# A change to a kernel

A Trainium2 kernel in raw Bass. Each change is traced through the code before it is run; then its result is given, and at the end why.

## The inputs

From the reference program:

~~~python
kernel_name = 'mk_gnn_preln_d2_gnn_r8_20d13c'
~~~

The reference program's inputs, by name, type and shape:

~~~text
x: float32 [1250, 512]
src: int32 [20000]
dst: int32 [20000]
L0_gnn_norm1_g: float32 [512]
L0_gnn_norm1_b: float32 [512]
L0_gnn_norm2_g: float32 [512]
L0_gnn_norm2_b: float32 [512]
L0_gnn_W_conv: float32 [512, 512]
L0_gnn_b_conv: float32 [512]
L0_gnn_Wq: float32 [512, 512]
L0_gnn_Wk: float32 [512, 512]
L0_gnn_Wv: float32 [512, 512]
L0_gnn_Wo: float32 [512, 512]
L0_gnn_proj: float32 [256, 64]
L1_gnn_eps: float32 []
L1_gnn_W1: float32 [512, 1024]
L1_gnn_b1: float32 [1024]
L1_gnn_g1: float32 [1024]
L1_gnn_be1: float32 [1024]
L1_gnn_W2: float32 [1024, 512]
L1_gnn_b2: float32 [512]
L1_gnn_g2: float32 [512]
L1_gnn_be2: float32 [512]
~~~

## The kernel

This version passes the check below. Parts that the changes do not touch are left out, as marked.

~~~python
from contextlib import ExitStack
import concourse.bass as bass
from concourse import mybir
F32 = mybir.dt.float32
F32R = mybir.dt.float32r
F16 = mybir.dt.float16
F8 = mybir.dt.float8e4
I32 = mybir.dt.int32
U8 = mybir.dt.uint8
ALU = mybir.AluOpType
ACT = mybir.ActivationFunctionType
AX = mybir.AxisListType
P = 128
KIB = 1024
N, D, HID, E = 1250, 512, 1024, 20000
HEADS, DH, M, MAXN = 8, 64, 256, 256
LN_EPS = BN_EPS = 1e-5
KEPS = 1e-6
T = 10
L = N // T
FB = D // P
HB = HID // P
# ... lines 23 to 36 left out
COLS = [(0, 450), (450, 400), (850, 400)]
NC = len(COLS)
# ... lines 39 to 45 left out
PARAMS = [("n1g", FB), ("n1b", FB), ("n2g", FB), ("n2b", FB), ("bc", FB),
          ("b1", HB), ("g1", HB), ("be1", HB), ("b2", FB), ("g2", FB), ("be2", FB)]
NPAR = sum(n for _, n in PARAMS)
PAR0 = {}
for _n, _k in PARAMS:
    PAR0[_n] = sum(k for _, k in PARAMS[:len(PAR0)])
SLOTS = [s.split() for s in (
    "hT0 hT1 hT2 K0 RG K1", "hT3 hT4 PT Q0", "hT5 hT6 N1 Q1", "hT7 hT8 N0 hT9 UK0", "FR P", "UQ0 V0", "MX0 V1", "QT0",
    "G0 UK1", "KV0 UQ1 R0 G1", "O0 R1 G2", "G3 R2 MX1", "QT1 R3 G4", "KV1 UK2 R4 G5", "O1 UQ2 R5 G6", "R6 G7",
# ... lines 55 to 61 stand in the diff
LAST_IN_1 = max(t for t in range(NW) if COUNT_BANK[t])
assert len(SLOTS) == NW + 1
LAST = "A31 F2 D2 A02 A12 A22 A32".split()
A1_FIRST = [(f, c) for f in (0, 1) for c in range(NC)]
A1_REST = [(f, c) for c in range(NC) for f in (2, 3)]
PAIR_BANKS = {f"UK{g}": (2, 3) for g in range(4)} | {f"{u}{g}": (4, 5) for g in range(4) for u in ("UQ", "QT")}
LONE_BANKS = {name: bank for bank, names in enumerate((
    "", "G1 G3 G5 G7 G9 A00 A20 A01 A21", "K0 N1 D1 TA0", "K1 F1 TA1", "PT Q1 WO0", "RG Q0 N0 WO1",
    "hT0 hT2 hT4 hT6 hT8 P MX0 MX1 MX2 MX3 KV0 KV1 KV2 KV3 O0 O1 O2 O3",
    "hT1 hT3 hT5 hT7 hT9 FR V0 V1 G0 G2 G4 G6 G8 D0 A10 A30 A11"))
# ... lines 72 to 74 left out
def plan_banks():
    place, used = {}, [0] * 8
    def take(name, bank):
        place[name] = (bank, used[bank])
        used[bank] += 1
    take("codes", 2)
    take("ranges", 3)
    for slot in SLOTS:
        for name in slot:
            if name in PAIR_BANKS:
                for bank in PAIR_BANKS[name]:
                    take(f"{name}.{bank % 2}", bank)
            elif name in LONE_BANKS:
                take(name, LONE_BANKS[name])
    for name, bank in zip(LAST, LAST_BANKS):
        take(name, bank)
# ... lines 91 to 93 left out
    take("x1", 7)
# ... lines 95 to 101 left out
    for b in range(HB):
        for c in range(NC):
# ... lines 104 to 112 left out
    for j, bank in enumerate(END_BANKS):
# ... lines 114 to 117 left out
OUT_TILES = [(0, 4), (4, 8), (8, 10)]
# ... lines 119 to 124 left out
PLACE = plan_banks()
class Own:
    def __init__(self, eng, sem):
        self.eng, self.sem, self.n = eng, sem, 0
    def mark(self, ins):
        self.n += 1
        ins.then_inc(self.sem, 1)
        return self.n
    def after(self, n):
        self.eng.wait_ge(self.sem, n)
    def step(self, ins):
        self.after(self.mark(ins))
def gnn_kernel(nc, x, src, dst, params, eps, w_conv, wq, wk, wv, wo, proj, w1, w2, out):
    with ExitStack() as ctx:
        sems = {}
        def sem(name):
            if name not in sems:
                sems[name] = ctx.enter_context(nc.semaphore(name))
            return sems[name]
        def place(name, shape, dt, kib):
            pad = nc.sbuf_tensor(name + "_at", [P, int(kib * KIB)], U8)
            pad.__enter__()
            it = nc.sbuf_tensor(name, shape, dt)
            t = it.__enter__()
            it.__exit__(None, None, None)
            pad.__exit__(None, None, None)
            return t
# ... lines 152 to 185 left out
        mv_f = place("mv_f", [P, HB, 2], F32, 86.84375)
        mv_row = place("mv_row", [L, T, 2], F32, 86.90625)
        bn_tmp = place("bn_tmp", [P, 2, HB], F32, 87)
        bn_s = place("bn_s", [P, HB], F32, 87.09375)
# ... lines 190 to 192 left out
        ln_s = place("ln_s", [L, T], F32, 87.25)
        ln_b = place("ln_b", [L, T], F32, 87.3125)
# ... lines 195 to 204 left out
        hh = place("hh", [L, T, D], F16, 45)
        hl = place("hl", [L, T, D], F16, 55)
        hT = place("hT", [P, FB, N], F32, 65)
        ring = place("ring", [CH, 2, G, CODES], F16, 112.75)
        S = place("S", [CH, 2, P, G], F16, 128.5)
# ... lines 210 to 215 left out
        attn = place("attn", [P, 2, D], F32, 174.25)
        attnT = place("attnT", [P, FB, MAXN], F32, 178.25)
        HR = T
        hring = place("hring", [L, HR, D], F32, 182.25)
        x_in = [place(f"x_in{n}", [L, 2, D], F32, at) for n, at in enumerate((45, 49, 53, 57, 61))]
# ... lines 221 to 227 left out
        qfT = place("qfT", [P, 2, 2, MAXN], F32, 194.25)
# ... lines 229 to 238 left out
        wC = place("wC", [P, FB, D], F32, 92)
        hn_hi = place("hn_hi", [P, 2, FB, L], F16, 132.5)
        hn_lo = place("hn_lo", [P, 2, FB, L], F16, 134.46875)
        wC_hi = place("wC_hi", [P, FB, D], F16, 100)
        wC_lo = place("wC_lo", [P, FB, D], F16, 104)
# ... lines 244 to 248 left out
        x1 = place("x1", [L, T, D], F32, 154)
# ... lines 250 to 252 left out
        sq1 = place("sq1", [P, 2, HID], F32, 138)
        w2_s = [place(f"w2_s{half}", [P, HB // 2, D], F32, at) for half, at in enumerate((112.75, 120.75))]
        w2_hi = place("w2_hi", [P, HB, D], F16, 198.25)
        w2_lo = place("w2_lo", [P, HB, D], F16, 190.25)
        sq2 = place("sq2", [P, HB // 2, D], F32, 198.25)
        ssq_w, mean_w, scale_w, undo_w = ([place(f"{kind}_w{layer}", [P, 2], F32, 85 + 0.0625 * k + 0.015625 * layer)
                                          for layer in range(2)]
# ... lines 260 to 265 stand in the diff
        ur = place("ur", [P, 2, N], F32, 74.8125)
        orr = place("orr", [P, 2, N], F32, 28)
        banks = [ctx.enter_context(nc.psum_tensor(f"bank{i}", [P, 512], F32)) for i in range(8)]
        full = [sem(f"full{i}") for i in range(8)]
        free = [sem(f"free{i}") for i in range(8)]
        def open_group(eng, name):
            bank, turn = PLACE[name]
            if turn:
                eng.wait_ge(free[bank], turn)
            return banks[bank]
        def close_group(ins, name):
            ins.then_inc(full[PLACE[name][0]], 1)
        def read_group(eng, name):
            bank, turn = PLACE[name]
            eng.wait_ge(full[bank], turn + 1)
            return banks[bank]
        def free_group(ins, name):
            ins.then_inc(free[PLACE[name][0]], 1)
# ... lines 284 to 290 left out
        def pcol(name, k=0, n=1):
            return par[:, PAR0[name] + k:PAR0[name] + k + n]
# ... lines 293 to 303 left out
        def store(eng, f, j, r):
            t0, t1 = out_tiles(f)[j]
            eng.dma_start(out_t[r, t0:t1, f * P:(f + 1) * P], x1[r, t0:t1, f * P:(f + 1) * P])\
# ... lines 307 to 310 left out
        def _(sp):
# ... lines 312 to 324 left out
            sp.wait_ge(full[PLACE["K1"][0]], PLACE["K1"][1] + 1)
            sp.dma_start(wB[:], w_t(wv)).then_inc(sem("d_wB"), 16)
            sp.wait_ge(full[PLACE["Q1"][0]], PLACE["Q1"][1] + 1)
            sp.dma_start(wA[:], w_t(wo)).then_inc(sem("d_wA"), 16)
            sp.wait_ge(full[PLACE["V1"][0]], PLACE["V1"][1] + 1)
            sp.dma_start(w1_s[1][:], w_t(w1)[:, 2:4, :]).then_inc(sem("d_w11"), 16)
            sp.wait_ge(sem("s_wcl"), 1)
            sp.wait_ge(full[PLACE["G0"][0]], PLACE["G0"][1] + 1)
# ... lines 333 to 336 left out
            sp.wait_ge(full[PLACE["WO1"][0]], PLACE["WO1"][1] + 1)
# ... lines 338 to 342 left out
            for f in range(FB):
                for n, j in enumerate(out_order(f)):
                    sp.wait_ge(sem("s_out"), 3 * f + n + 1)
# ... lines 346 to 349 left out
        def _(pool):
# ... lines 351 to 382 left out
            def row_scales(i, n, done):
                s, b = ln_s[:, i:i + n], ln_b[:, i:i + n]
                own.step(pool.tensor_tensor(s, ln_tmp[:, 0, i:i + n], minus_half[0:L, 0:n], ALU.pow))
                pool.tensor_tensor(b, ln_tmp[:, 1, i:i + n], s, ALU.mult).then_inc(done, 1)
            def inverse_root(k, done):
                pool.tensor_tensor(bn_tmp[:, 1, k:k + 1], var_eps[:, k:k + 1], minus_half[:, 0:1], ALU.pow).then_inc(done, 1)
            def batch_scales(k, n, g, b, done):
# ... lines 390 to 393 left out
                pool.tensor_tensor(t, b, bn_tmp[:, 0, k:k + n], ALU.subtract).then_inc(done, 1)
# ... lines 395 to 401 left out
            batch_scales(0, FB, pcol("n1g", 0, FB), pcol("n1b", 0, FB), sem("s_bn1"))
            pool.wait_ge(sem("s_bn1"), 1)
            factor = wscale[:, 0:1].broadcast_to([P, FB])
            pool.tensor_tensor(bn_0[:, 0, :], bn_s[:, 0:FB], factor, ALU.mult).then_inc(sem("s_bn0"), 1)
            pool.tensor_tensor(bn_0[:, 1, :], bn_t[:, 0:FB], factor, ALU.mult).then_inc(sem("s_bn0"), 1)
# ... lines 407 to 411 left out
            for f in range(FB - 1):
                pool.wait_ge(sem("s_mv2"), f + 1)
                batch_scales(f, 1, pcol("n2g", f), pcol("n2b", f), sem("s_bn2"))
            pool.wait_ge(sem("s_mv2"), FB)
            inverse_root(FB - 1, sem("s_root2"))
            def add_rows(i):
                pool.wait_ge(sem("s_hb"), i + 1)
                pool.wait_ge(sem("s_hhb"), i + 1)
                pool.tensor_tensor(x1[:, i, :], x1[:, i, :], hring1[:, i % 3, :], ALU.add).then_inc(sem("s_x1h"), 1)
            for i in range(T):
                pool.wait_ge(sem("s_mvb"), i + 1)
                row_scales(i, 1, sem("s_rsb"))
# ... lines 424 to 428 left out
            def low_agg1(order):
                nonlocal n
                for f, ci in order:
                    c0, w = COLS[ci]
                    pool.wait_ge(sem("s_agh1"), n + 1)
                    pool.tensor_tensor(agg_lo[:, f, c0:c0 + w], aggf[:, n % 4, 0:w],
                                       agg_hi[:, f, c0:c0 + w], ALU.subtract)\
# ... lines 436 to 439 left out
            def low_z(b):
                pool.wait_ge(sem("s_ah"), b + 1)
                pool.tensor_tensor(a_lo[:, b, :], zr[:, b % 2, :], a_hi[:, b, :], ALU.subtract)\
                    .then_inc(sem("s_al"), 1)
            for b in range(HB):
                pool.wait_ge(sem("s_mvz"), b + 1)
                batch_scales(b, 1, pcol("g1", b), pcol("be1", b), sem("s_bnz"))
                if b < HB - 1:
                    low_z(b)
            for f in range(FB - 1):
                pool.wait_ge(sem("s_mvu"), f + 1)
                batch_scales(f, 1, pcol("g2", f), pcol("be2", f), sem("s_bnu"))
            pool.wait_ge(sem("s_mvu"), FB)
            inverse_root(FB - 1, sem("s_rootu"))
        @block.scalar
        def _(act):
            act.wait_ge(sem("s_const"), NCONST)
            act.activation(neg_id[:], ident[:], ACT.Copy, scale=-1.0).then_inc(sem("s_negid"), 1)
            act.dma_start(par_r[:], params).then_inc(sem("d_par"), 16)
            for a in range(2):
                act.dma_start(proj_d[:, :, a * DH:(a + 1) * DH], proj.rearrange("(a p) d -> p a d", p=P))\
                   .then_inc(sem("d_par"), 16)
            act.dma_start(eps_col[:], eps.broadcast_to([P, 1])).then_inc(sem("d_par"), 16)
# ... lines 463 to 471 stand in the diff
                act.activation(hring[:, i % HR, :], x_tile(i), ACT.Relu,
                               bias=ln_b[:, i:i + 1], scale=ln_s[:, i:i + 1]).then_inc(sem("s_h"), 1)
            SCALE = float(DH) ** -0.25
            def attention(name):
                if name[:2] == "hT":
                    rows_T(int(name[2]))
                elif name == "PT":
                    ps = read_group(act, name)
                    copy(projT[:], ps[:, 0:M])
                    free_group(copy(par[:], ps[:, M:M + NPAR]), name)
                elif name[0] == "N":
                    ps = read_group(act, name)
                    free_group(copy(dg[:, int(name[1]), :], ps[0:HEADS, 0:MAXN]), name)
                elif name[0] == "V":
                    nt = int(name[1])
                    act.wait_ge(sem("s_vones"), 1)
                    ps = read_group(act, name)
                    free_group(copy(vaug[:, nt, :, 0:DH], ps[:].rearrange("p (h d) -> p h d", h=HEADS)), name)
                elif name in ("Q0", "Q1", "K0", "K1"):
                    a, f = "QK".index(name[0]), 2 * int(name[1])
                    ps = read_group(act, name)[:].rearrange("p (f n) -> p f n", f=2)
                    copy(tqk[:, a, f:f + 2, :], ps, SCALE).then_inc(sem("s_tqk"), 1)
                    free_group(act.activation(sq[:, a, f:f + 2, :], ps, ACT.Square, scale=SCALE), name)
                elif name[:2] == "MX":
                    g = int(name[2])
                    act.wait_ge(sem("s_nbk"), g + 1)
                    if g == 0:
                        act.wait_ge(full[PLACE["hT9"][0]], PLACE["hT9"][1] + 1)
                    if g >= 2:
                        act.wait_ge(full[PLACE[f"KV{g - 2}"][0]], PLACE[f"KV{g - 2}"][1] + 1)
                    for j, h in enumerate(heads_of(name)):
                        ps = read_group(act, f"UK{g}.{j}")
                        act.activation(kf[:, h % 4, 0, :], ps[:, 0:M], ACT.Exp, bias=nbk[:, h, 0:1])
                        act.activation(kf[:, h % 4, 1, :], ps[:, M:], ACT.Exp, bias=nbk[:, h, 1:2])\
                           .then_inc(sem("s_ek"), 1)
                    for j, h in enumerate(heads_of(name)):
                        act.wait_ge(sem("s_ek"), h + 1)
                        act.sem_inc(free[PLACE[f"UK{g}.{j}"][0]], 1)
                        act.activation(kf[:, h % 4], kf[:, h % 4], ACT.Identity, bias=keps[:, 0:1], scale=1.0 / 16)\
                           .then_inc(sem("s_kf"), 1)
                elif name[:2] == "UQ":
                    g = int(name[2])
                    if g:
                        act.wait_ge(full[PLACE[f"QT{g - 1}.1"][0]], PLACE[f"QT{g - 1}.1"][1] + 1)
                    else:
                        act.wait_ge(full[PLACE["hT5"][0]], PLACE["hT5"][1] + 1)
                    for j, h in enumerate(heads_of(name)):
# ... lines 519 to 524 left out
                        act.sem_inc(free[PLACE[f"UQ{g}.{j}"][0]], 1)
# ... lines 526 to 530 left out
                elif name[:2] == "QT":
                    g = int(name[2])
                    if g:
                        act.wait_ge(full[PLACE[f"O{g - 1}"][0]], PLACE[f"O{g - 1}"][1] + 1)
                    for j in range(2):
                        ps = read_group(act, f"{name}.{j}")
                        free_group(act.activation(qfT[:, j], ps[:].rearrange("p (m n) -> p m n", m=2), ACT.Identity,
                                                  bias=keps[:, 0:1], scale=1.0 / 16), f"{name}.{j}")
# ... lines 539 to 543 left out
            def normed(i):
# ... lines 545 to 547 left out
                if i == 2:
                    act.wait_ge(full[PLACE["G0"][0]], PLACE["G0"][1] + 1)
# ... lines 550 to 552 left out
                act.wait_ge(free[PLACE[f"hT{i}"][0]], PLACE[f"hT{i}"][1] + 1)
                for f in range(FB):
                    ins = act.activation(hn[:, i % 2, f, :], hT[:, f, i * L:(i + 1) * L], ACT.Identity,
                                         bias=b[:, f:f + 1], scale=s[:, f:f + 1])
# ... lines 557 to 560 left out
            def conv_weights_high():
                act.wait_ge(sem("s_wscale"), 1)
                act.activation(wC_hi[:], wC[:], ACT.Identity, scale=wscale[:, 0:1]).then_inc(sem("s_wch"), 1)
# ... lines 564 to 570 left out
            def weight_mean(layer):
                name = f"F{layer + 1}"
                ps = read_group(act, name)
                copy(mean_w[layer][:, 0:1], ps[:, 0:1], 1.0 / (D * HID)).then_inc(sem(f"s_mean_w{layer}"), 1)
                act.wait_ge(sem(f"s_mean_w{layer}"), 1)
                act.sem_inc(free[PLACE[name][0]], 1)
# ... lines 577 to 581 left out
            def conv_high(i):
                ps = read_group(act, f"G{i}")
                copy(hh[:, i, :], ps[0:L, :]).then_inc(sem("s_gh"), 1)
# ... lines 585 to 611 left out
            for t in range(len(SLOTS)):
# ... lines 613 to 617 left out
                for name in [n for n in SLOTS[t] if not late(n)] if t else ():
                    if name == "FR":
                        ps = read_group(act, name)
                        copy(wcol[:, 0:1], ps[:, 0:1], 1.0 / D).then_inc(sem("s_fr"), 1)
                        act.wait_ge(sem("s_fr"), 1)
                        act.sem_inc(free[PLACE[name][0]], 1)
# ... lines 624 to 640 left out
                if t < NW:
                    act.wait_ge(sem("s_win"), t + 1)
                    copy(at_of(AT, t), counts_of(t)).then_inc(sem("s_at"), 1)
                if "FR" in SLOTS[t]:
                    conv_weights_high()
                if t in SQ1_AT:
                    if t == SQ1_AT[0]:
                        act.wait_ge(full[PLACE["UQ3.1"][0]], PLACE["UQ3.1"][1] + 1)
# ... lines 649 to 655 left out
            act.wait_ge(full[PLACE["O3"][0]], PLACE["O3"][1] + 1)
# ... lines 657 to 661 left out
            for f in range(FB):
                act.wait_ge(sem("s_bn2"), f + 1)
                for y0, y1 in ([(0, N)], [(0, N)], [(0, L), (L, N)], Y_PIECES[1:])[f]:
                    y = hT[:, f, y0:y1]
                    act.activation(y, y, ACT.Identity, bias=bn_t[:, f:f + 1], scale=bn_s[:, f:f + 1])\
                       .then_inc(sem("s_yna"), 1)
            def rows_T1(i):
                ps = read_group(act, f"g{i}")
                if i == 0:
                    act.wait_ge(sem("s_agg_terms"), 1)
                free_group(act.activation(hT[:, :, i * L:(i + 1) * L],
                                          ps[:, 0:FB * L].rearrange("p (f l) -> p f l", f=FB),
                                          ACT.Identity, scale=agg_terms[:, 3:4]), f"g{i}")
            for i in range(T):
                act.wait_ge(sem("s_rsb"), i + 1)
                if i >= 3:
# ... lines 678 to 687 stand in the diff
            n = 0
            def high_agg1(order):
                nonlocal n
                for f, ci in order:
                    c0, w = COLS[ci]
                    act.wait_ge(sem("s_agf1"), n + 1)
                    copy(agg_hi[:, f, c0:c0 + w], aggf[:, n % 4, 0:w]).then_inc(sem("s_agh1"), 1)
# ... lines 695 to 697 left out
            def z_out(b, ci):
# ... lines 699 to 701 left out
                ps = read_group(act, f"Z{b}{ci}")
                if b == ci == 0:
                    act.wait_ge(sem("s_undo"), 1)
                ins = act.activation(zr[:, b % 2, c0:c0 + w], ps[:, 0:w], ACT.Identity, bias=pcol("b1", b),
                                     scale=undo_w[0][:, 0:1])
                free_group(ins, f"Z{b}{ci}")
            def z_norm(b):
                act.wait_ge(sem("s_bnz"), b + 1)
                for c0, w in [(0, N)] if b < HB - 1 else COLS:
                    z = zr[:, b % 2, c0:c0 + w]
                    act.activation(z, z, ACT.Relu, bias=bn_t[:, b:b + 1], scale=bn_s[:, b:b + 1])\
# ... lines 713 to 720 left out
            def u_out(f, ci):
                c0, w = COLS[ci]
                ps = read_group(act, f"U{f}{ci}")
                if f == FB - 1:
                    act.wait_ge(sem("s_end_stats"), ci + 1)
                ins = act.activation(ur[:, f % 2, c0:c0 + w], ps[:, 0:w], ACT.Identity, bias=pcol("b2", f),
                                     scale=undo_w[1][:, 0:1])
                free_group(ins, f"U{f}{ci}")
            def u_norm(f):
                act.wait_ge(sem("s_bnu"), f + 1)
                if f >= 2:
                    act.wait_ge(full[PLACE[f"out{f - 2}2"][0]], PLACE[f"out{f - 2}2"][1] + 1)
                if f == FB - 1:
                    for ci in range(NC):
                        bank, turn = PLACE[f"U{f}{ci}"]
                        act.wait_ge(free[bank], turn + 1)
                for j, (t0, t1) in enumerate(out_tiles(f)):
                    if f == FB - 1 and j in END_DVE:
                        continue
                    act.activation(orr[:, f % 2, t0 * L:t1 * L], ur[:, f % 2, t0 * L:t1 * L], ACT.Relu,
                                   bias=bn_t[:, f:f + 1], scale=bn_s[:, f:f + 1])\
# ... lines 742 to 749 left out
            for n, j in enumerate(END_ORDER):
                act.wait_ge(sem("s_out"), 3 * (FB - 1) + n + 1)
                store(act, FB - 1, j, ROWS[1])
        @block.vector
        def _(dve):
            own = Own(dve, sem("own_dve"))
# ... lines 756 to 786 left out
            dve.wait_ge(free[PLACE["ranges"][0]], PLACE["ranges"][1] + 1)
# ... lines 788 to 795 left out
            dve.sem_inc(sem("s_halves"), 1)
            dve.tensor_tensor(rng_f[:, 3:4], rng_f[:, 2:3], rng_f[:, 1:2], ALU.subtract).then_inc(sem("s_span"), 1)
            def window_rows():
                ps = read_group(dve, "RG")
                own.step(dve.tensor_copy(win_p[:], ps[0:NW, 0:4]))
                dve.sem_inc(free[PLACE["RG"][0]], 1)
# ... lines 802 to 807 left out
                dve.sem_inc(sem("s_ranges"), 1)
# ... lines 809 to 814 left out
            dve.wait_ge(free[PLACE["codes"][0]], PLACE["codes"][1] + 1)
            n_raw = [0]
            def attention(name):
                if name == "P":
# ... lines 819 to 821 left out
                    dve.wait_ge(free[PLACE[name][0]], PLACE[name][1] + 1)
                elif name[:2] == "UK":
# ... lines 824 to 827 left out
                    dve.sem_inc(sem("s_kmax"), 1)
                elif name[:2] == "MX":
# ... lines 830 to 833 left out
                    dve.sem_inc(free[PLACE[name][0]], 1)
                    dve.scalar_tensor_tensor(nbk[:, 2 * g:2 * g + 2, :], diag[:, 1, 2 * g:2 * g + 2, :], -1.0,
                                             kmaxall[:, 2 * g:2 * g + 2].unsqueeze(2).broadcast_to([P, 2, 2]),
                                             ALU.mult, ALU.subtract).then_inc(sem("s_nbk"), 1)
                elif name[:2] == "UQ":
                    for j, h in enumerate(heads_of(name)):
                        ps = read_group(dve, f"{name}.{j}")
                        own.step(dve.tensor_reduce(qmax[:, h, :], ps[:].rearrange("p (n m) -> p n m", n=2), AX.X, ALU.max))
                        dve.scalar_tensor_tensor(nbq[:, h, :], diag[:, 0, h, :], -1.0, qmax[:, h, :],
                                                 ALU.mult, ALU.subtract).then_inc(sem("s_nbq"), 1)
# ... lines 844 to 854 left out
                elif name[0] == "D":
# ... lines 856 to 860 left out
                    else:
                        dve.wait_ge(free[PLACE[name][0]], PLACE[name][1] + 1)
# ... lines 863 to 865 left out
                    if name in LAST:
                        dve.sem_inc(free[PLACE[name][0]], 1)
                elif name[:2] == "WO":
# ... lines 869 to 877 left out
                    dve.sem_inc(free[PLACE[name][0]], 1)
            n_deg = [0]
            def weight_low(layer, half):
# ... lines 881 to 884 left out
                dve.scalar_tensor_tensor(lo[:, ks, :], raw_w[half][:], scale_w[layer][:, 0:1], hi[:, ks, :],
                                         ALU.mult, ALU.subtract).then_inc(sem(f"s_w{layer + 1}l"), 1)
            def aggregate_terms():
# ... lines 888 to 894 left out
                dve.sem_inc(sem("s_agg_terms"), 1)
            def undo_terms():
# ... lines 897 to 902 left out
                dve.sem_inc(sem("s_undo"), 1)
            def feature_stats(f, ci, ap):
                return dve.bn_stats(st_f[:, f, ci, :], ap)
            def tile_stats(i):
                dve.wait_ge(free[PLACE[f"hT{i}"][0]], PLACE[f"hT{i}"][1] + 1)
                for f in range(FB):
                    own.mark(dve.bn_stats(st_1[:, f, i, :], hT[:, f, i * L:(i + 1) * L]))
            def normed_parts(i):
                dve.wait_ge(sem("s_hn"), i + 1)
                if i >= 3:
                    dve.wait_ge(full[PLACE[f"G{i - 2}"][0]], PLACE[f"G{i - 2}"][1] + 1)
                own.step(dve.tensor_copy(hn_hi[:, i % 2], hn[:, i % 2]))
                dve.tensor_tensor(hn_lo[:, i % 2], hn[:, i % 2], hn_hi[:, i % 2], ALU.subtract).then_inc(sem("s_hns"), 1)
# ... lines 916 to 929 left out
            def low_counts(t):
# ... lines 931 to 936 left out
                with dve.Else():
                    dve.wait_ge(sem("s_win"), t + 1)
                    dve.sem_inc(sem(f"s_lo{t % 2}"), 1)
# ... lines 940 to 967 left out
            def mean_rows(name):
# ... lines 969 to 975 left out
                if name in RAW:
                    dve.wait_ge(free[PLACE[name][0]], PLACE[name][1] + 1)
# ... lines 978 to 980 left out
                else:
                    ps = read_group(dve, name)
                    free_group(dve.tensor_tensor(tmp, ps[:, 0:w], rdb[:, c0:c0 + w], ALU.mult), name)
                    dve.wait_ge(free[PLACE[name][0]], PLACE[name][1] + 1)
# ... lines 985 to 1017 left out
            for t in range(NW):
# ... lines 1019 to 1030 left out
                for name in SLOTS[t - 1] if t else ():
                    if name[:2] == "hT":
                        tile_stats(int(name[2]))
                        if name == f"hT{T - 1}":
                            own.after(own.n)
                            for f in range(FB):
                                own.mark(dve.bn_aggr(mv_f[:, f, :], st_1[:, f].rearrange("p c s -> p (c s)")))
                            own.after(own.n)
                            feature_terms(0, FB).then_inc(sem("s_mv1"), 1)
                if t == SPLIT_AT:
                    dve.wait_ge(sem("s_wch"), 1)
                    dve.scalar_tensor_tensor(wC_lo[:], wC[:], wscale[:, 0:1], wC_hi[:], ALU.mult, ALU.subtract)\
# ... lines 1043 to 1046 left out
                    piece(name)
                    if name == "O3":
                        weight_low(0, 0)
            low_counts(NW - 1)
            weight_low(0, 1)
            aggregate_terms()
# ... lines 1053 to 1068 stand in the diff
                dve.tensor_tensor(hl[:, i, :], hring1[:, i % 3, :], hh[:, i, :], ALU.subtract)\
                   .then_inc(sem("s_hlb"), 1)
            for i in range(T):
                if i % 5 == 0:
                    dve.wait_ge(sem(f"d_x1{i // 5}"), 32)
                ps = read_group(dve, f"x{i}")
                ins = dve.tensor_tensor(x1[:, i, :], ps[0:L, :], x1[:, i, :], ALU.add)
                free_group(ins, f"x{i}")
                dve.wait_ge(free[PLACE[f"x{i}"][0]], PLACE[f"x{i}"][1] + 1)
# ... lines 1078 to 1084 stand in the diff
            own.after(own.n)
            for k, (f, ci) in enumerate(A1_FIRST + A1_REST):
                c0, w = COLS[ci]
                if k == 0:
                    dve.wait_ge(free[7], PLACE["g9"][1] + 1)
                ps = read_group(dve, f"B{f}{ci}")
                if k >= 4:
                    dve.wait_ge(sem("s_agl1"), k - 3)
                ins = dve.scalar_tensor_tensor(aggf[:, k % 4, 0:w], ps[:, 0:w], agg_terms[:, 1:2],
                                               hT[:, f, c0:c0 + w], ALU.mult, ALU.add).then_inc(sem("s_agf1"), 1)
                dve.wait_ge(sem("s_agf1"), k + 1)
                dve.sem_inc(free[PLACE[f"B{f}{ci}"][0]], 1)
            def z_stats(b, ci):
                c0, w = COLS[ci]
                bank, turn = PLACE[f"Z{b}{ci}"]
                dve.wait_ge(free[bank], turn + 1)
                own.mark(feature_stats(b, ci, zr[:, b % 2, c0:c0 + w]))
# ... lines 1102 to 1104 left out
            for b in range(HB):
# ... lines 1106 to 1112 left out
                own.after(own.n)
                own.step(feature_moments(b))
                feature_terms(b, 1).then_inc(sem("s_mvz"), 1)
            for ci, (c0, w) in enumerate(COLS):
# ... lines 1117 to 1119 left out
                dve.tensor_tensor(a_lo[:, HB - 1, c0:c0 + w], z, hi, ALU.subtract)\
                   .then_inc(sem("s_al_last"), 1)
            dve.wait_ge(sem("s_x1h"), T)
            def out_add(f, pieces):
                for j in pieces:
                    t0, t1 = out_tiles(f)[j]
                    ps = read_group(dve, f"out{f}{j}")
                    o = x1[:, t0:t1, f * P:(f + 1) * P]
                    u = ps[0:L, 0:(t1 - t0) * P].rearrange("p (t d) -> p t d", d=P)
                    ins = dve.scalar_tensor_tensor(o, u, 0.0, o, ALU.max, ALU.add)
                    if f == FB - 1:
                        ins.then_inc(sem("s_out"), 1)
                        continue
# ... lines 1133 to 1138 stand in the diff
                    bank, turn = PLACE[f"U{f}{ci}"]
                    if f < FB - 1:
                        dve.wait_ge(free[bank], turn + 1)
                        own.mark(feature_stats(f, ci, ur[:, f % 2, c0:c0 + w]))
                    else:
                        ps = read_group(dve, f"U{f}{ci}")[:, 0:w]
                        feature_stats(f, ci, ps).then_inc(sem("s_end_stats"), 1)
                    if f and ci and (f, ci) != (FB - 1, NC - 1):
                        out_add(f - 1, ((0, 1), (2,))[ci - 1])
                own.after(own.n)
                if f == FB - 1:
                    dve.wait_ge(sem("s_end_stats"), NC)
                own.step(feature_moments(f))
                if f < FB - 1:
                    feature_terms(f, 1).then_inc(sem("s_mvu"), 1)
                else:
                    dve.tensor_scalar(var_eps[:, f:f + 1], mv_f[:, f, 1:2], undo_w[1][:, 1:2], BN_EPS, ALU.mult, ALU.add)\
# ... lines 1156 to 1172 stand in the diff
            def mm(o, l, r, start, stop):
                return pe.matmul(o, l, r, start=start, stop=stop, skip_group_check=True)
            def keep_busy(n, ps):
                for _ in range(n):
                    mm(ps[:, 0:COLS[0][1]], ones16[:], ones16[:, 0:1].broadcast_to([P, COLS[0][1]]), True, True)
            pe.wait_ge(sem("s_ones"), 1)
            keep_busy(SPARE["start"], banks[0])
# ... lines 1180 to 1194 left out
            keep_busy(SPARE["ranges"], banks[0])
            def turn_rows(i, rows, slots, h_done, name):
                pe.wait_ge(sem(h_done), i + 1)
                ps = open_group(pe, name)
                for f in range(FB):
                    ins = pe.transpose(ps[:, f * L:(f + 1) * L], rows[:, i % slots, f * P:(f + 1) * P], ident[0:L, 0:L])
                close_group(ins, name)
# ... lines 1202 to 1209 left out
            def aggregate(kind, blocks, ci):
                c0, w = COLS[ci]
                groups = []
                for f in blocks:
                    ps, fs = open_group(pe, f"{kind}{f}{ci}"), slice(f * P, (f + 1) * P)
                    groups.append((ps[:, 0:w],
                                   [(h[:, k, fs], AT[:, k, c0:c0 + w]) for k in range(T) for h in (hh, hl)],
# ... lines 1217 to 1220 left out
            def released(name):
                bank, turn = PLACE[name]
                pe.wait_ge(free[bank], turn + 1)
# ... lines 1224 to 1226 left out
            def attention(name):
# ... lines 1228 to 1268 left out
                if name[0] == "R":
# ... lines 1270 to 1273 left out
                    mm(banks[PLACE[f"G{i}"][0]][0:L, :], neg_id[0:L, 0:L], hh[:, i, :], False, True)\
# ... lines 1275 to 1280 left out
                        pe.wait_ge(sem("s_at"), windows)
                        low_done(windows)
                        released("G9")
                    aggregate("A", (f,), ci)
                    return
                if name[:2] == "hT":
# ... lines 1287 to 1294 stand in the diff
                    ps = open_group(pe, name)
                    for a in range(2):
                        pe.transpose(ps[:, a * P:(a + 1) * P], proj_d[:, a, :], ident[:])
                    ins = pe.transpose(ps[:, M:M + NPAR], par_r[:], ident[0:NPAR, 0:NPAR])
                elif name[0] == "V":
                    nt = int(name[1])
                    pe.wait_ge(sem("d_wB"), 32)
                    ps = open_group(pe, name)
                    for k in range(FB):
                        ins = mm(ps[:], hT[:, k, nt * P:(nt + 1) * P], wB[:, k, :], k == 0, k == FB - 1)
                elif name in ("Q0", "Q1", "K0", "K1"):
# ... lines 1306 to 1308 left out
                    for j in range(2):
                        f = 2 * int(name[1]) + j
                        for k in range(FB):
                            ins = mm(ps[:, j * MAXN:(j + 1) * MAXN], w[:, k, f * P:(f + 1) * P], hT[:, k, 0:MAXN],
                                     k == 0, k == FB - 1)
                elif name[0] == "D":
# ... lines 1315 to 1324 left out
                elif name[0] == "N":
# ... lines 1326 to 1329 left out
                    for f in range(FB):
                        ins = mm(ps[0:HEADS, 0:MAXN], head_sel[:, f, :], sq[:, a, f, :], f == 0, f == FB - 1)
                elif name == "P":
# ... lines 1333 to 1432 left out
            for t in range(NW):
# ... lines 1434 to 1462 left out
                with pe.Else():
                    pe.sem_inc(sem("s_grp"), 1)
# ... lines 1465 to 1468 left out
            def agg1_rows(k):
                pe.wait_ge(sem("s_hlb"), k + 1)
                for f, ci in A1_FIRST:
                    c0, w = COLS[ci]
                    name = f"B{f}{ci}"
                    ps = open_group(pe, name) if k == 0 else banks[PLACE[name][0]]
                    fs = slice(f * P, (f + 1) * P)
                    mm(ps[:, 0:w], hh[:, k, fs], AT[:, k, c0:c0 + w], k == 0, False)
                    ins = mm(ps[:, 0:w], hl[:, k, fs], AT[:, k, c0:c0 + w], False, k == T - 1)
                    if k == T - 1:
                        close_group(ins, name)
            def agg1_extra():
                pe.wait_ge(sem("s_hlb"), T)
                with pe.If_lt(big_r, most_r):
                    for f, ci in A1_FIRST:
                        c0, w = COLS[ci]
                        fs = slice(f * P, (f + 1) * P)
                        for k in range(T):
                            for h in (hh, hl):
# ... lines 1488 to 1495 left out
            keep_busy(14, spare)
            for i in range(T):
                ps = open_group(pe, f"x{i}")
                for f in range(FB):
                    y_done(i, f)
                    ins = pe.transpose(ps[0:L, f * P:(f + 1) * P], hT[:, f, i * L:(i + 1) * L], ident[:])
# ... lines 1502 to 1508 stand in the diff
                turn_rows(i, hring1, 3, "s_hb", f"g{i}")
                if i == T - 1:
                    agg1_extra()
                agg1_rows(i)
            for ci in range(NC):
                aggregate("B", (2, 3), ci)
            pe.wait_ge(sem("s_w1l"), 2)
            for b in range(HB):
                for ci in range(NC):
# ... lines 1518 to 1525 left out
            def out_rows(f, pieces):
                for j in pieces:
                    t0, t1 = out_tiles(f)[j]
# ... lines 1529 to 1533 left out
                    for i in range(t0, t1):
                        ins = pe.transpose(ps[0:L, (i - t0) * P:(i - t0 + 1) * P],
                                           orr[:, f % 2, i * L:(i + 1) * L], ident[:])
                    close_group(ins, f"out{f}{j}")
            for f in range(FB):
                fs = slice(f * P, (f + 1) * P)
                if f == 0:
                    pe.wait_ge(sem("s_w2l"), 2)
                    for k in range(HB):
                        for ci in range(NC):
# ... lines 1544 to 1548 left out
                            ps = open_group(pe, f"U{f}{ci}") if k == 0 else banks[PLACE[f"U{f}{ci}"][0]]
# ... lines 1550 to 1588 left out
~~~

## The check

Each version is built for the chip and then run in the instruction-level simulator with its race detector on. The run must end, and the outputs must be finite and agree with the reference within bounds. A version can fail by a data race, a semaphore race, a deadlock, NaN or inf, wrong values, a read of memory that it has not written, or a refusal by the build. The simulator fills memory that was never written with NaN and refuses most reads of bytes that still belong to an earlier tile.

## Change 1, to the kernel above

~~~diff
--- before.py
+++ after.py
@@ -55,7 +55,7 @@
     "MX2 R7 G8", "QT2 R8 G9", "KV2 UK3 R9 D0", "O2 UQ3 A00", "A10", "MX3 A20", "QT3 A30 F1", "KV3 D1 A01",
     "O3 A11", "TA0 TA1 A21 WO0 WO1")]
 SQ_AT, SPLIT_AT, H_AT = 2, 6, 6
-SPARE = {"start": 20, "ranges": 5, "hT0": 3, "hT1": 3, "hT2": 4}
+SPARE = {"start": 20, "ranges": 5, "hT0": 3, "hT1": 3, "hT2": 2}
 LONE_FROM = 8
 COUNT_BANK = [t % 2 if t < LONE_FROM else 0 for t in range(NW)]
 COUNT_PREV = [max((u for u in range(t) if COUNT_BANK[u] == COUNT_BANK[t]), default=None) for t in range(NW)]
@@ -260,6 +260,7 @@
                                          for k, kind in enumerate(("ssq", "mean", "scale", "undo")))
         agg_terms = place("agg_terms", [P, 4], F32, 85.25)
         hring1 = place("hring1", [L, 3, D], F32, 146)
+        first_row = place("first_row", [L, D], F32, 152)
         a_hi = place("a_hi", [P, HB, N], F16, 8)
         a_lo = place("a_lo", [P, HB, N], F16, 45)
         zr = place("zr", [P, 2, N], F32, 65)
@@ -463,9 +464,11 @@
             def copy(o, i, scale=1.0):
                 return act.activation(o, i, ACT.Copy, scale=scale)
             def rows_T(i):
-                ps = read_group(act, f"hT{i}")
-                free_group(copy(hT[:, :, i * L:(i + 1) * L],
-                                ps[:, 0:FB * L].rearrange("p (f l) -> p f l", f=FB)), f"hT{i}")
+                ps = read_group(act, f"hT{i}")[:, 0:FB * L].rearrange("p (f l) -> p f l", f=FB)
+                first = MAXN - i * L if i == MAXN // L else 0
+                if first:
+                    copy(hT[:, :, i * L:MAXN], ps[:, :, 0:first]).then_inc(sem("s_first_rows"), 1)
+                free_group(copy(hT[:, :, i * L + first:(i + 1) * L], ps[:, :, first:]), f"hT{i}")
             def rows(i):
                 act.wait_ge(sem(f"d_x{i // 2}"), 32)
                 act.wait_ge(sem("s_rs"), i + 1)
@@ -678,10 +681,10 @@
                     act.wait_ge(sem("s_x1h"), i - 2)
                     act.wait_ge(sem("s_hlb"), i - 2)
                     act.wait_ge(full[7], PLACE[f"g{i - 3}"][1] + 1)
-                act.activation(hring1[:, i % 3, :], x1[:, i, :], ACT.Relu,
-                               bias=ln_b[:, i:i + 1], scale=ln_s[:, i:i + 1]).then_inc(sem("s_hb"), 1)
-                act.activation(hh[:, i, :], x1[:, i, :], ACT.Relu,
-                               bias=ln_b[:, i:i + 1], scale=ln_s[:, i:i + 1]).then_inc(sem("s_hhb"), 1)
+                parts = [(hring1[:, i % 3, :], "s_hb"), (hh[:, i, :], "s_hhb")]
+                for o, done in parts if i else parts[::-1]:
+                    act.activation(o, x1[:, i, :], ACT.Relu, bias=ln_b[:, i:i + 1], scale=ln_s[:, i:i + 1])\
+                       .then_inc(sem(done), 1)
                 if i:
                     rows_T1(i - 1)
             rows_T1(T - 1)
@@ -1053,16 +1056,24 @@
             for name in SLOTS[NW] + LAST:
                 piece(name)
             def last_scales(k, g, b, root, done, meanwhile=lambda: None):
-                own.mark(dve.scalar_tensor_tensor(bn_tmp[:, 0, k:k + 1], mv_f[:, k, 0:1], -1.0, g, ALU.mult, ALU.mult))
+                shift = own.mark(dve.scalar_tensor_tensor(bn_tmp[:, 0, k:k + 1], mv_f[:, k, 0:1], -1.0, g,
+                                                          ALU.mult, ALU.mult))
                 meanwhile()
+                own.after(shift)
                 dve.wait_ge(root, 1)
-                own.step(dve.tensor_tensor(bn_s[:, k:k + 1], bn_tmp[:, 1, k:k + 1], g, ALU.mult))
+                own.mark(dve.tensor_tensor(bn_s[:, k:k + 1], bn_tmp[:, 1, k:k + 1], g, ALU.mult))
                 own.step(dve.scalar_tensor_tensor(bn_t[:, k:k + 1], bn_tmp[:, 1, k:k + 1], bn_tmp[:, 0, k:k + 1], b,
                                                   ALU.mult, ALU.add))
                 dve.sem_inc(done, 1)
             k, y = FB - 1, hT[:, FB - 1, 0:L]
             last_scales(k, pcol("n2g", k), pcol("n2b", k), sem("s_root2"), sem("s_bn2"))
             dve.tensor_scalar(y, y, bn_s[:, k:k + 1], bn_t[:, k:k + 1], ALU.mult, ALU.add).then_inc(sem("s_ynd"), 1)
+            def first_low():
+                dve.wait_ge(sem("s_rsb"), 1)
+                own.step(dve.tensor_scalar(first_row[:], x1[:, 0, :], ln_s[:, 0:1], ln_b[:, 0:1], ALU.mult, ALU.add))
+                dve.wait_ge(sem("s_hhb"), 1)
+                dve.scalar_tensor_tensor(hl[:, 0, :], first_row[:], 0.0, hh[:, 0, :], ALU.max, ALU.subtract)\
+                   .then_inc(sem("s_hlb"), 1)
             def low_rows(i):
                 dve.wait_ge(sem("s_hb"), i + 1)
                 dve.wait_ge(sem("s_hhb"), i + 1)
@@ -1078,7 +1089,9 @@
                 own.step(dve.bn_stats(st_row[:, i % 2, :], x1[:, i, :]))
                 own.step(dve.bn_aggr(mv_row[:, i, :], st_row[:, i % 2, :]))
                 row_terms(i).then_inc(sem("s_mvb"), 1)
-                if i:
+                if i == 1:
+                    first_low()
+                elif i:
                     low_rows(i - 1)
             low_rows(T - 1)
             undo_terms()
@@ -1133,6 +1146,17 @@
                     own.step(ins)
                     dve.sem_inc(free[PLACE[f"out{f}{j}"][0]], 1)
                     dve.sem_inc(sem("s_out"), 1)
+            def during_root():
+                f = FB - 2
+                t0, t1 = OUT_TILES[2]
+                ps = read_group(dve, f"out{f}2")
+                o = x1[:, t0:t1, f * P:(f + 1) * P]
+                u = ps[0:L, 0:(t1 - t0) * P].rearrange("p (t d) -> p t d", d=P)
+                free_group(dve.scalar_tensor_tensor(o, u, 0.0, o, ALU.max, ALU.add), f"out{f}2")
+                dve.wait_ge(full[PLACE[f"out{f - 1}2"][0]], PLACE[f"out{f - 1}2"][1] + 1)
+                for ci in range(NC):
+                    bank, turn = PLACE[f"U{FB - 1}{ci}"]
+                    dve.wait_ge(free[bank], turn + 1)
             for f in range(FB):
                 for ci in range(NC):
                     c0, w = COLS[ci]
@@ -1156,17 +1180,14 @@
                        .then_inc(sem("s_mvu"), 1)
                     own.step(dve.tensor_scalar(mv_f[:, f, 0:1], mv_f[:, f, 0:1], undo_w[1][:, 0:1], pcol("b2", f),
                                                ALU.mult, ALU.add))
-                    last_scales(f, pcol("g2", f), pcol("be2", f), sem("s_rootu"), sem("s_bnu"),
-                                lambda: out_add(f - 1, (2,)))
+                    last_scales(f, pcol("g2", f), pcol("be2", f), sem("s_rootu"), sem("s_bnu"), during_root)
             f = FB - 1
-            dve.wait_ge(full[PLACE[f"out{f - 2}2"][0]], PLACE[f"out{f - 2}2"][1] + 1)
-            for ci in range(NC):
-                bank, turn = PLACE[f"U{f}{ci}"]
-                dve.wait_ge(free[bank], turn + 1)
             for j in END_DVE:
                 t0, t1 = END_TILES[j]
                 dve.tensor_scalar(orr[:, f % 2, t0 * L:t1 * L], ur[:, f % 2, t0 * L:t1 * L], bn_s[:, f:f + 1],
                                   bn_t[:, f:f + 1], ALU.mult, ALU.add).then_inc(sem(f"s_e{j}"), 1)
+            dve.wait_ge(free[PLACE[f"out{f - 1}2"][0]], PLACE[f"out{f - 1}2"][1] + 1)
+            dve.sem_inc(sem("s_out"), 1)
             out_add(f, END_ORDER)
         @block.tensor
         def _(pe):
@@ -1287,8 +1308,9 @@
                     turn_rows(int(name[2]), hring, HR, "s_h", name)
                     return
                 if name[0] in "VQK" and name[:2] not in ("KV", "QT") and not hT_ready[0]:
-                    for i in range(3):
+                    for i in range(2):
                         released(f"hT{i}")
+                    pe.wait_ge(sem("s_first_rows"), 1)
                     hT_ready[0] = True
                 if name == "PT":
                     pe.wait_ge(sem("d_par"), 64)
@@ -1502,7 +1524,10 @@
                 close_group(ins, f"x{i}")
                 if i < 3:
                     keep_busy(6, spare)
-                if i >= 2:
+                if i == 2:
+                    agg1_rows(0)
+                    turn_rows(0, hring1, 3, "s_hb", "g0")
+                elif i > 2:
                     turn_rows(i - 2, hring1, 3, "s_hb", f"g{i - 2}")
                     agg1_rows(i - 2)
             for i in (T - 2, T - 1):
~~~

### Trace

1. The diff, hunk by hunk.
- `SPARE["hT2"]` goes from 4 to 2 filler matmul groups.
- New SBUF `first_row` is [125, 512] F32 at 152 KiB.
- `rows_T` splits the copy of tile 2 and adds semaphore `s_first_rows`.
- The ACT row loop writes `hh` before `hring1` at i = 0.
- `last_scales` marks the shift and the `bn_s` write, with waits moved.
- `first_low` is new on DVE: it reads `x1[:, 0]`, `ln_s`, `ln_b` and `hh[:, 0]`, and writes `first_row` and `hl[:, 0]`. It replaces `low_rows(0)`.
- `during_root` replaces `out_add(2, (2,))` and takes over the waits that stood before the `END_DVE` loop. `s_out` for out22 is raised after that loop.
- PE waits for hT0, hT1 and `s_first_rows` instead of hT0 to hT2.
- PE at i = 2 runs `agg1_rows(0)` before `turn_rows(0)`.

2. Split copy. L = 125 and MAXN = 256, so MAXN // L = 2 and `first` = 256 - 250 = 6 for i = 2 only. The first copy writes columns 250:256 from `ps[:, :, 0:6]`, the second 256:375 from `ps[:, :, 6:]`. Other tiles have `first` = 0 and copy everything. Both pieces are ordinary fp32 PSUM reads on ACT.

3. Does PE read unwritten `hT`? K0 and Q0 use `hT[:, k, 0:MAXN]`, and V uses `nt * P:(nt + 1) * P`, ending at 256. hT0 and hT1 supply 0:250, and `pe.wait_ge(sem("s_first_rows"), 1)` supplies 250:256. The second copy may still run beside those matmuls, but on columns from 256 up. DVE's `tile_stats(2)` waits on hT2's free count, which sits on the second copy. The first copy is earlier on the same engine, and the Trainium skill's PSUM page calls the ScalarE queue strict FIFO. Bank 6 is released only by that second copy, so hT4 cannot overwrite the six columns early. This closes.

4. Space of `first_row`: 512 × 4 = 2048 bytes, 152 to 154 KiB. `hring1` spans 146 + 6 = 152, and `x1` starts at 154 and ends at 174. `sq1` spans 138 to 146. The printed neighbours touch but do not overlap. Some placements are left out, so an older resident of 152 to 154 cannot be excluded by print. The write comes as late as the first use of `hring1` beside it.

5. ACT at i = 0: `parts[::-1]` gives `hh` with `s_hhb`, then `hring1` with `s_hb`. Both waits in `add_rows` and `low_rows` name both semaphores, so exchanging them loses nothing. For i = 3, slot 0 of `hring1` needs `s_x1h` 1, `s_hlb` 1 and g0 full; `first_low` still gives `s_hlb` 1.

6. `first_low` values. `s_rsb` ≥ 1 follows Pool's `ln_b` write, and `ln_s` was waited by `own.step`. DVE's own write of `x1[:, 0]` was awaited through the x0 free count. `own.step` completes `first_row`, then `s_hhb` ≥ 1 covers `hh[:, 0]`. The result is max(x·s + b, 0) - hh, equal to the old low part up to fp32 rounding. The calls at i = 1 (first), i = 2 (rows 1), ..., 9 (rows 8) and the final `low_rows(9)` total T increments.

7. Who writes `x1[:, 0]` afterwards? Pool: `pool.tensor_tensor(x1[:, i, :], x1[:, i, :], hring1[:, i % 3, :], ALU.add)`, after only `s_hb` and `s_hhb`. Formerly DVE's `low_rows(0)` did not read `x1`; now it does. ACT can raise both semaphores while DVE's `tensor_scalar` is pending, so those waits do not order the pair. The remaining order comes through `pool.wait_ge(sem("s_mvb"), i + 1)`. DVE raises `s_mvb` to 2 just before `first_low` and to 3 after its awaited read. If `add_rows(0)` runs in Pool's trip 2 or later, the pair is ordered; if it runs in trip 1 it races.

8. The deciding call is in the five left-out lines after `row_scales(i, 1, sem("s_rsb"))`. The printed constraints allow both: ACT's i = 3 needs only `s_x1h` ≥ 1, which either lag gives. The three `hring1` slots and PE's own lag of two tiles are compatible with a Pool lag of two. No printed line shows trip 1, so this stays an open risk, not a shown fault.

9. Deadlock at the PE exchange? `agg1_rows(0)` needs `s_hlb` 1, hence x1 added by DVE, `s_rsb` 1 and `s_hhb` 1. PE has already sent x0 and x1, and ACT's i = 0 needs no g group. ACT's `rows_T1(0)` comes after its i = 1 work and waits on g0, which follows the aggregation. No cycle. `hh[:, 0]` is ordered for PE because DVE waited `s_hhb` before raising `s_hlb`. `keep_busy(6, spare)` still precedes opening the B banks.

10. `last_scales`. `own.after(shift)` completes `bn_tmp[:, 0]`, and `root` completes `bn_tmp[:, 1]`. The `bn_s` and `bn_t` instructions do not read each other. The wait of the last `own.step` covers both increments, and only then is `done` raised. In the first call `meanwhile` does nothing, with the same result.

11. `during_root`: f = 2 and tiles 8:10, with out22 full before the add. The printed loop already ran `out_add(1, (2,))` at f = 2, ci = 2, so the out12 wait is already met. The waits on U30, U31 and U32 need ACT's `u_out(3, ci)`, fed by `s_end_stats`, which DVE has waited to 3. DVE raises `s_bnu` only after waiting for those frees, so they must precede ACT's wait on `s_bnu` in `u_norm(3)`, and they do: ACT issues every `u_out(3, ci)` before `u_norm(3)`. No cycle. The `END_DVE` writes keep both moved protections: out12 for `orr` slot 1, and the U frees for `ur`.

12. `s_out`: out20 and out21 bring it to 8. After `dve.wait_ge(free[...out22...])` the late `sem_inc` makes 9, before any piece of `out_add(f, END_ORDER)`. SP's threshold 3·2 + 2 + 1 = 9 therefore implies the out22 add has landed. The free increment rides on the add itself, so PE cannot overwrite its source early.

13. The riskiest access is the new DVE read of `x1[:, 0]` against Pool's residual add. It is closed if Pool lags two tiles, by `s_mvb` 3 following `own.step` of `first_row`. Everything printed elsewhere closes, and no certain failure is shown. The forecast is a pass, with a data race on that pair as the main alternative.

Verdict before the run: it passes the check (chance of passing: 71 in 100).

### Result

The version passed the check. It also gave the right result on a Trainium2 chip.

## Why change 1 passed

A near version failed with a data race:

~~~text
RaceCondition: Single-core race (core 0)
READ(bn_tmp) without proper synchronization with prior op WRITE(bn_tmp) which is DVE instruction #476, but this READ is only synchronized with DVE instructions through #475.
Prior Instruction I-7332 : DVE TensorScalarPtr out=[dt.float32@bn_tmp_set+3:[[16, 128], [1, 1]]] in=[dt.float32@mv_f_set+6:[[16, 128], [1, 1]], -1, dt.float32@par_set+11:[[56, 128], [1, 1]]] op0=AluOpType.mult reverse0=False op1=AluOpType.mult reverse1=False apply_transpose=False is_tensor_scalar_addr=False is_scalar_tensor_tensor=True is_tensor_tensor_scan=False negate_second_output=False  update:S[own_dve]++1
[cut]
~~~

From that version to this one:

~~~diff
--- before.py
+++ after.py
@@ -1057,6 +1057,8 @@
                 piece(name)
             def last_scales(k, g, b, root, done, meanwhile=lambda: None):
-                own.mark(dve.scalar_tensor_tensor(bn_tmp[:, 0, k:k + 1], mv_f[:, k, 0:1], -1.0, g, ALU.mult, ALU.mult))
+                shift = own.mark(dve.scalar_tensor_tensor(bn_tmp[:, 0, k:k + 1], mv_f[:, k, 0:1], -1.0, g,
+                                                          ALU.mult, ALU.mult))
                 meanwhile()
+                own.after(shift)
                 dve.wait_ge(root, 1)
                 own.mark(dve.tensor_tensor(bn_s[:, k:k + 1], bn_tmp[:, 1, k:k + 1], g, ALU.mult))
~~~

The easiest place to break is `last_scales`. The `bn_s` write changed from `own.step` to `own.mark`, so it no longer waits. The next instruction, which writes `bn_t`, reads `bn_tmp[:, 0, k:k + 1]`, written by the `shift` instruction on the same engine. `own.after(shift)` keeps it right, and `root` covers only Pool's `bn_tmp[:, 1]`.

The near version lacks only `shift =` and `own.after(shift)`. Its message names the write: `bn_tmp_set+3`, `mv_f_set+6` and `par_set+11` are k = 3 with `n2g` (8 + 3 = 11), so this is the first call, whose `meanwhile` does nothing. The read is "only synchronized with DVE instructions through #475", while the write is #476. The reader is not named in the part shown; likely it is the `bn_t` instruction, the only reader of `bn_tmp[:, 0]` in `last_scales`.

In the kernel before the change, `own.step` on `bn_s` waited on the `own_dve` count including the shift's increment, so the `bn_t` read was covered.

The deciding rule comes from the message, and the Trainium skill's Vector engine page agrees: the DRAIN does not make a same-engine read-after-write safe, though it says one intervening DVE op also removes the stale read. The near version has one such op, `bn_s`. Harm on a chip from it was not run.

The trace in hindsight. Step 10 decided it: it found that `own.after(shift)` completes `bn_tmp[:, 0]` before `bn_t` is formed, and that `bn_s` and `bn_t` do not read each other. Steps 7, 8 and 13 left Pool's residual add against DVE's new read of `x1[:, 0]` open, because the call stands in left-out lines. The pass shows that the detector met no race on that pair; the printed lines still do not show which Pool trip calls `add_rows(0)`. Step 4 likewise could not see every placement near 152 KiB; the pass shows no fault there either.

To carry over. When a wait after one instruction is dropped to batch it with the next, list every earlier unwaited write on that engine which the dropped wait also covered, and check that each later reader still comes after a wait or an explicit drain that covers that write.
